# A change to a kernel

A Trainium2 kernel in raw Bass. Each change is traced through the code before it is run; then its result is given, and at the end why.

## The inputs

The reference program's inputs, by name, type and shape:

~~~text
x: float32 [6250, 256]
src: int32 [200000]
dst: int32 [200000]
L0_gnn_W1: float32 [256, 512]
L0_gnn_a_src1: float32 [4, 128]
L0_gnn_a_dst1: float32 [4, 128]
L0_gnn_b1: float32 [512]
L0_gnn_prelu_w: float32 []
L0_gnn_W2: float32 [512, 256]
L0_gnn_a_src2: float32 [1, 256]
L0_gnn_a_dst2: float32 [1, 256]
L0_gnn_b2: float32 [256]
L0_mix_wq: float32 [256, 256]
L0_mix_wk: float32 [256, 256]
L0_mix_wv: float32 [256, 256]
L0_mix_wo: float32 [256, 256]
L0_mix_bo: float32 [256]
L0_mix_ln_k_g: float32 [64]
L0_mix_ln_k_b: float32 [64]
L0_mix_ln_v_g: float32 [64]
L0_mix_ln_v_b: float32 [64]
L0_ffn_Wg: float32 [256, 8]
L0_ffn_bg: float32 [8]
L0_ffn_W1: float32 [8, 256, 1024]
L0_ffn_b1: float32 [8, 1024]
L0_ffn_W2: float32 [8, 1024, 256]
L0_ffn_b2: float32 [8, 256]
~~~

## The kernel

This version passes the check below. Parts that the changes do not touch are left out, as marked.

~~~python
from contextlib import ExitStack
import concourse.bass as bass
from concourse import mybir
ALU = mybir.AluOpType
ACT = mybir.ActivationFunctionType
F32 = mybir.dt.float32
I32 = mybir.dt.int32
BF16 = mybir.dt.bfloat16
AX_X = mybir.AxisListType.X
P = 128
N = 6250
D = 256
DK = D // P
NT = -(-N // P)
NP = NT * P
LAST = N - (NT - 1) * P
U = 7
TRIPS = NT // U
UPARTS = ((0, 4), (4, U))
assert TRIPS * U == NT
EDGES = 200000
TPS = 2
# ... lines 23 to 26 left out
HEADS1 = 4
F1 = 512
MIX_HEADS = 8
HD = 64
EPS = 1e-5
SLOPE = 0.2
# ... lines 33 to 37 left out
SP = SJ * P
CS = 10
# ... lines 40 to 42 left out
GROUP = 4
CGROUPS = CT // GROUP
BLOCK_ROW = 2 * TPS * P + 2
HALF_ROW = 264
ROW1 = 2 * HALF_ROW
ROW2 = HALF_ROW
# ... lines 49 to 53 left out
NEXP = 8
# ... lines 55 to 57 left out
class Memory:
    program = None
    def __init__(self, nc, ctx, stage):
        self.nc, self.ctx, self.stage = nc, ctx, stage
        self.sems = []
        self.starts = []
        Memory.program = Memory.program or ctx
    def sb(self, name, shape, dt=F32):
        return self.ctx.enter_context(self.nc.sbuf_tensor(f"{self.stage}_{name}", shape, dt))
    def ps(self, name, shape, dt=F32):
        return self.ctx.enter_context(self.nc.psum_tensor(f"{self.stage}_{name}", shape, dt))
    def swdge_sem(self, name):
        self.sems.append(self.program.enter_context(self.nc.semaphore(f"{self.stage}_{name}")))
        return self.sems[-1]
    def sem(self, name, starts=0):
        self.sems.append(self.ctx.enter_context(self.nc.semaphore(f"{self.stage}_{name}")))
        self.starts.append((self.sems[-1], starts))
        return self.sems[-1]
    def clear_semaphores(self):
        with self.nc.Block() as block:
            @block.sync
            def _(sp):
                for sem in self.sems:
                    sp.sem_clear(sem)
                for sem, starts in self.starts:
                    if starts:
                        sp.sem_inc(sem, starts)
def after(engine, sem, n):
    engine.wait_ge(sem, n + 1)
def part_of(j):
    return 0 if j < UPARTS[0][1] else 1
def spread(ap, axis, n):
    shape = list(ap.shape)
    return ap.unsqueeze(axis).to_broadcast(shape[:axis] + [n] + shape[axis:])
def by_head(ap, heads, f):
    parts = ap.shape[-1] // HALF_ROW
    of = ap.rearrange("p (a c) -> p a c", a=parts)[:, :, 0:heads * (f + 1)]
    return of.rearrange("p a (h f) -> p a h f", h=heads)
def constants(nc, k):
    with nc.sbuf_tensor("node_i", [P, NT], I32) as node_i, nc.sbuf_tensor("count_i", [P, P], I32) as count_i, nc.Block() as block:
        @block.gpsimd
        def _(pool):
            nc.gpsimd.memset(k["ident"][:, :], 0.0)
            nc.gpsimd.memset(k["ones"][:, :], 1.0)
            nc.gpsimd.memset(k["zeros"][:, :], 0.0)
            nc.gpsimd.iota(node_i[:, :], [[P, NT]], base=0, channel_multiplier=1)
            nc.gpsimd.iota(count_i[:, :], [[1, P]], base=0, channel_multiplier=0)
            pool.drain()
            nc.gpsimd.affine_select(out=k["ident"][:, :], in_=k["ident"][:, :], compare_op=ALU.not_equal, fill=1.0,
                                    base=0, pattern=[[-1, P]], channel_multiplier=1)
            nc.gpsimd.tensor_copy(k["node"][:, :], node_i[:, :])
            nc.gpsimd.tensor_copy(k["count"][:, :], count_i[:, :])
def first_pass(nc, k, d):
    with ExitStack() as ctx:
# ... lines 112 to 114 left out
        avec = m.sb("avec", [P, 2 * HEADS1, P])
        aprod = m.sb("aprod", [P, HEADS1, P])
# ... lines 117 to 125 left out
        h_out = m.sb("h_out", [P, U, ROW1])
# ... lines 127 to 160 left out
        pH = m.ps("pH", [P, 2, F1])
# ... lines 162 to 168 left out
        XPARTS = [(c, min(c + XP, NT)) for c in range(0, NT, XP)]
# ... lines 170 to 172 left out
        weights_in = m.sem("weights_in")
        weights_ready = m.sem("weights_ready")
        stats_done = m.sem("stats_done")
        root_done = m.sem("root_done")
        normed = m.sem("normed")
        turned = m.sem("turned")
        turned_out = m.sem("turned_out")
        multiplied = m.sem("multiplied")
        h_copied = m.sem("h_copied")
        a_copied = m.sem("a_copied")
        row_ready = m.sem("row_ready")
        tails_cleared = m.sem("tails_cleared")
# ... lines 185 to 205 left out
        with nc.Block() as block:
# ... lines 207 to 236 left out
                        sp.dma_start(d["h1"].rearrange("(t p) c -> p t c", p=P)[:, tiles, :], h_out[:, lo:hi, :]).then_inc(stored[s], 16)
# ... lines 238 to 243 left out
            def _(pool):
                nc.gpsimd.iota(window_i[:, :], [[1, NW]], base=1, channel_multiplier=0)
                pool.drain()
                nc.gpsimd.tensor_copy(window[:, :], window_i[:, :])
                pool.drain()
                pool.sem_inc(window_ready, 1)
                pool.wait_ge(run_row_ready, 1)
                pool.indirect_dma_start(run_i[:, :], None, d["dst"].rearrange("(r c) -> r c", c=C),
                                        bass.IndirectOffsetOnAxis(ap=row_i[:, 0:1], axis=0)).then_inc(run_in, 16)
                pool.wait_ge(walk_ready, 1)
                for j in range(SJ):
                    pool.indirect_dma_start(edges[:, j, :], None, d["edges"],
                                            bass.IndirectOffsetOnAxis(ap=etile_i[:, j:j + 1], axis=0)).then_inc(edges_in, 16)
# ... lines 257 to 286 left out
            def _(dve):
# ... lines 288 to 308 left out
                def attention_weights():
                    dve.wait_ge(weights_in, 16 * WLOADS)
                    for kk in range(DK):
                        for s in range(2):
                            nc.vector.tensor_tensor(aprod[:, :, :], w1[:, kk, :].rearrange("p (h f) -> p h f", f=P),
                                                    avec[:, s * HEADS1:(s + 1) * HEADS1, :], ALU.mult)
                            dve.drain()
                            nc.vector.tensor_reduce(wa[:, kk, s * HEADS1:(s + 1) * HEADS1], aprod[:, :, :], AX_X, ALU.add)
                            dve.drain()
                    dve.sem_inc(weights_ready, 1)
# ... lines 319 to 354 left out
                    nc.vector.tensor_scalar(diag[:, :], k["ident"][:, 0:NW], rowend[:, 0:1], None, ALU.mult).then_inc(ends_ready, 1)
# ... lines 356 to 404 left out
                def copy_table(q):
# ... lines 406 to 408 left out
                    to = (meta[:, 0, steps, :], meta[:, 1, steps, :], index[:, steps, :])[n]
# ... lines 410 to 434 left out
                    nc.vector.tensor_copy(k["attn1"][:, t, :], pA[:, t % 2, 0:2 * HEADS1]).then_inc(a_copied, 1)
# ... lines 436 to 440 left out
            def _(pe):
                def turn(t):
                    pe.wait_ge(normed, t + 1)
                    for kk in range(DK):
                        last = nc.tensor.transpose(pT[:, t % 2, kk * P:(kk + 1) * P], xn[:, t % U, kk * P:(kk + 1) * P],
                                                   k["ident"][:, :])
                    last.then_inc(turned, 1)
# ... lines 448 to 453 left out
                        nc.tensor.transpose(turned_w, at_window[:, :], k["ident"][:, :]).then_inc(windows_turned, 1)
# ... lines 455 to 487 left out
def walk_pass(nc, k, d, layer, H, A, F, attn, acc, table):
    HP = H // A
    FH = F // H
    OUT = HP * (FH + 2)
    WIDE = OUT + HP
    RS = 2 if H > 1 else 3
# ... lines 494 to 496 left out
    HA = H - 1 if H > 1 else H
    RK = H * (CT + 1)
    SPREAD = 3 * 2 * H
    AHEAD = RS * CS
# ... lines 501 to 504 left out
    with ExitStack() as ctx:
# ... lines 506 to 512 left out
        goal = m.sb("goal", [P, CS, 3, 2 * H], BF16)
# ... lines 514 to 532 left out
        if mixing:
# ... lines 534 to 558 left out
            pS = m.ps("pS", [P, 2, P])
# ... lines 560 to 585 left out
        peak = pC[:, 196:196 + RK]
# ... lines 587 to 594 left out
        rows_in = [m.swdge_sem(f"rows_in{r}") for r in range(RS)]
# ... lines 596 to 610 left out
        weights_ready = m.sem("weights_ready")
# ... lines 612 to 615 left out
        multiplied = m.sem("multiplied", starts=AHEAD)
# ... lines 617 to 647 left out
        with nc.Block() as block:
            @block.sync
            def _(sp):
# ... lines 651 to 658 left out
                def load_goals(n, i, r):
                    sp.wait_ge(tables_in[r % IS], tables_of(i, r))
                    sp.sem_inc(part_seen, 1)
                    at = windows_of(mybir.EngineType.SP, r)
                    for s in range(CS):
                        sp.dma_start(goal[:, s, :, :], target[:, at[s], :, :]).then_inc(goals_in, 16)
                def load_resets(n, r):
                    of = d["resets"].rearrange("s u w e -> (s u) (w e)")
# ... lines 667 to 674 left out
                def mix_loads():
# ... lines 676 to 681 left out
                    for s in range(2):
                        rows = slice(s * HD, (s + 1) * HD)
# ... lines 684 to 738 left out
            def _(pool):
                def gather(c, i, r):
                    pool.wait_ge(index_in[r % TS], index_of(i, r))
                    for s in range(CS):
                        pool.wait_ge(multiplied, c * CS + s + 1)
                        pool.sem_inc(index_seen, 1)
                        for t in range(s * TPS, (s + 1) * TPS):
                            pool.indirect_dma_start(ring[:, r % RS, t, :], None, table,
                                                    bass.IndirectOffsetOnAxis(ap=index[:, r % TS, t:t + 1], axis=0)).then_inc(rows_in[r % RS], 16)
                loop(gather)(pool)
            @block.scalar
            def _(act):
# ... lines 751 to 760 left out
                def scale(c, i, r, s):
                    act.wait_ge(weights_ready, c + 1)
                    for t in range(s * TPS, (s + 1) * TPS):
                        for h in range(HA):
                            at = h // HP * HALF_ROW + h % HP * (FH + 1)
# ... lines 766 to 786 left out
            def _(pe):
# ... lines 788 to 801 left out
                    nc.tensor.transpose(terms_t, best[:, :, :].rearrange("p h t -> p (h t)"), k["ident"][:, :]).then_inc(best_turned, 1)
# ... lines 803 to 805 left out
                    nc.tensor.matmul(ends_ahead, ahead_max[:, P - 1:P], k["ident"][0:RK, 0:RK], start=True, stop=True)
                    nc.tensor.matmul(ends_back, back_max[:, 0:1], k["ident"][0:RK, 0:RK], start=True, stop=True).then_inc(ends_out, 1)
# ... lines 808 to 873 left out
                    nc.tensor.transpose(peak, full_max[:, :], k["ident"][0:RK, 0:RK]).then_inc(peaks_turned, 1)
                def multiply(c, i, r, s):
# ... lines 876 to 915 left out
            def _(dve):
# ... lines 917 to 947 left out
                def normalise(t):
                    dve.wait_ge(rooted, t + 1)
                    nc.vector.reciprocal(srec[:, :], sroot[:, :])
                    dve.drain()
                    if t >= 1:
                        dve.wait_ge(sums_taken, t)
                    nc.vector.tensor_tensor(kvn[:, :].rearrange("p (h e) -> p h e", e=HD), pKV[:, :].rearrange("p (h e) -> p h e", e=HD),
                                            spread(srec[:, :], 2, HD), ALU.mult).then_inc(kv_normed, 1)
                def mean_of_outer():
# ... lines 957 to 959 left out
                        nc.vector.tensor_tensor(diag[:, :], pR[:, D + q * P:D + (q + 1) * P], k["ident"][:, :], ALU.mult)
# ... lines 961 to 971 left out
                    for q in range(2):
                        for s in range(2):
                            rows = slice(s * HD, (s + 1) * HD)
# ... lines 975 to 1013 left out
                def terms(n, i, r):
# ... lines 1015 to 1018 left out
                    own = terms_of(r).rearrange("p (t a) h -> p a h t", a=A)
# ... lines 1020 to 1067 left out
                def ratios(n, i, r):
# ... lines 1069 to 1071 left out
                    if HA < H:
                        at = HA // HP * HALF_ROW + HA % HP * (FH + 1) + FH
                        nc.vector.tensor_copy(weight_k, ring[:, r % RS, :, at])
                        dve.drain()
                def scale(c, i, r, g):
                    if HA < H:
                        at = HA // HP * HALF_ROW + HA % HP * (FH + 1)
                        rows = ring[:, r % RS, g * GROUP:(g + 1) * GROUP, at:at + FH]
                        nc.vector.tensor_tensor(rows, rows, spread(weight_k[:, g * GROUP:(g + 1) * GROUP], 2, FH), ALU.mult).then_inc(dve_scaled, 1)
                def add(c, i, r, s, w):
# ... lines 1082 to 1084 left out
                    to = acc[:, w, :, :]
# ... lines 1086 to 1096 left out
                def chunk(c, i, r):
# ... lines 1098 to 1101 left out
                    at = windows_of(mybir.EngineType.DVE, r)
# ... lines 1103 to 1136 left out
                    if n:
                        ratios(*n)
                        hits(*n, 0)
                        scale(*n, 0)
                    add(c, i, r, 8, at[8])
                    add(c, i, r, 9, at[9])
# ... lines 1143 to 1150 left out
                gaps(0, 0, 0)
                hits(0, 0, 0, 0)
                ratios(0, 0, 0)
# ... lines 1154 to 1206 stand in the diff
    with ExitStack() as ctx:
# ... lines 1208 to 1348 stand in the diff
        PICKS = 4
        base = m.sb("base", [P, 3, U, D])
        rows = m.sb("rows", [P, 3, U, ROW2])
# ... lines 1352 to 1360 left out
        wg = m.sb("wg", [P, DK, NEXP])
        bg = m.sb("bg", [P, NEXP])
# ... lines 1363 to 1370 left out
        valid = m.sb("valid", [P, NT])
        tri = m.sb("tri", [P, P])
        before = m.sb("before", [P, NT, NEXP])
        total = m.sb("total", [P, NT, NEXP])
# ... lines 1375 to 1387 left out
        empty = m.sb("empty", [P, TT])
        pT = m.ps("pT", [P, 2, 512])
        pG = m.ps("pG", [P, 2, 512])
# ... lines 1391 to 1396 stand in the diff
        self_weighed = m.sem("self_weighed")
        self_added = m.sem("self_added")
        x1_ready = m.sem("x1_ready")
# ... lines 1400 to 1415 left out
        gate_ready = m.sem("gate_ready")
        gate_stored = m.sem("gate_stored")
        m.clear_semaphores()
# ... lines 1419 to 1427 stand in the diff
                        sp.wait_ge(self_added, (g - 2) * U)
                        sp.wait_ge(y_ready, (g - 2) * U)
                        sp.wait_ge(x1_stored[g % 3], 16 * (g // 3))
                    sp.dma_start(base[:, g % 3, :, :], d["base"].rearrange("(t p) c -> p t c", p=P)[:, tiles, :]).then_inc(base_in[g % 3], 16)
                    sp.dma_start(rows[:, g % 3, :, :], d["h2"].rearrange("(t p) c -> p t c", p=P)[:, tiles, :]).then_inc(base_in[g % 3], 16)
                def store_x1(g):
                    sp.wait_ge(x1_ready, (g + 1) * U)
                    if g < TRIPS - 1:
# ... lines 1436 to 1439 left out
                                     base[:, g % 3, 0:U - 1, :]).then_inc(x1_stored[g % 3], 16)
                        sp.dma_start(d["out"][(NT - 1) * P:N, :], base[0:LAST, g % 3, U - 1, :]).then_inc(x1_stored[g % 3], 16)
                def store_y(g):
# ... lines 1443 to 1448 stand in the diff
                    if g >= 1:
                        store_y(g - 1)
                    if g + 2 < TRIPS:
                        load_rows(g + 2)
                store_y(TRIPS - 1)
                sp.wait_ge(gate_ready, 1)
                sp.dma_start(d["y"].rearrange("(t p) c -> p t c", p=P)[:, :, D:], gate[:, :, :]).then_inc(gate_stored, 16)
                for q in range(3):
                    sp.wait_ge(x1_stored[q], 16 * (len(range(q, TRIPS, 3)) + (q == (TRIPS - 1) % 3)))
                for q in range(2):
                    sp.wait_ge(y_stored[q], 16 * len(range(q, TRIPS, 2)))
                sp.wait_ge(gate_stored, 16)
            @block.gpsimd
            def _(pool):
                nc.gpsimd.memset(tri[:, :], 1.0)
                pool.drain()
                nc.gpsimd.affine_select(out=tri[:, :], in_=tri[:, :], compare_op=ALU.is_gt, fill=0.0,
                                        base=0, pattern=[[1, P]], channel_multiplier=-1)
                pool.drain()
                pool.sem_inc(tri_ready, 1)
                for t in range(NT):
                    g, j = t // U, t % U
                    pool.wait_ge(self_weighed, t + 1)
                    nc.gpsimd.tensor_tensor(base[:, g % 3, j, :], rows[:, g % 3, j, 0:D], base[:, g % 3, j, :], ALU.add).then_inc(self_added, 1)
            @block.scalar
            def _(act):
                def root(g):
                    tiles = slice(g * U, (g + 1) * U)
                    act.wait_ge(stats_done, g + 1)
                    nc.scalar.activation(half[:, tiles], var[:, tiles], ACT.Sqrt, bias=eps[:, 0:1]).then_inc(root_done, 1)
                def norm(t):
# ... lines 1480 to 1485 left out
                    nc.scalar.activation(y[:, g % 2, j, :], base[:, g % 3, j, :], ACT.Identity, bias=shift[:, t:t + 1],
                                         scale=rstd[:, t:t + 1]).then_inc(y_ready, 1)
                def copy_turned(t):
# ... lines 1489 to 1491 left out
                    nc.scalar.copy(yT[:, t % 2, :, :].rearrange("p k n -> p (k n)"), pT[:, t % 2, 0:D]).then_inc(yT_ready, 1)
                def weigh(t):
                    g, j = t // U, t % U
# ... lines 1495 to 1500 stand in the diff
                for g in range(TRIPS):
                    norm(g * U)
                    norm(g * U + 1)
                    for j in range(U):
                        copy_turned(g * U + j)
                        if j + 2 < U:
                            norm(g * U + j + 2)
                        if g + 2 < TRIPS:
                            weigh((g + 2) * U + j)
                        if j == 2 and g + 1 < TRIPS:
                            root(g + 1)
                act.wait_ge(gap_ready, 1)
                nc.scalar.activation(best[:, :], best[:, :], ACT.Exp).then_inc(gap_done, 1)
            @block.tensor
            def _(pe):
                pe.wait_ge(loads_in, 48)
                def turn(t):
                    g, j = t // U, t % U
                    pe.wait_ge(y_ready, t + 1)
                    if t >= 2:
                        pe.wait_ge(yT_ready, t - 1)
                    for kk in range(DK):
                        last = nc.tensor.transpose(pT[:, t % 2, kk * P:(kk + 1) * P], y[:, g % 2, j, kk * P:(kk + 1) * P], k["ident"][:, :])
                    last.then_inc(y_turned, 1)
# ... lines 1525 to 1547 left out
            def _(dve):
                nc.vector.memset(eps[:, :], EPS)
                nc.vector.memset(ones_row[:, :], 1.0)
                def residual(g):
# ... lines 1552 to 1554 left out
                        nc.vector.scalar_tensor_tensor(out=base[:, g % 3, j, :], in0=acc[:, t, 0, 0:D], scalar=k["rdenom"][:, t, 0:1],
                                                       in1=base[:, g % 3, j, :], op0=ALU.mult, op1=ALU.add).then_inc(x1_ready, 1)
# ... lines 1557 to 1562 left out
                    nc.vector.tensor_tensor(half[:, tiles], stats[:, tiles, 1], stats[:, tiles, 4], ALU.subtract)
# ... lines 1564 to 1574 left out
                    nc.vector.scalar_tensor_tensor(out=shift[:, tiles], in0=mean[:, tiles], scalar=-0.5, in1=rstd[:, tiles],
                                                   op0=ALU.mult, op1=ALU.mult).then_inc(scale_ready, 1)
                def keep_logits(g):
# ... lines 1578 to 1583 stand in the diff
                for g in range(1, TRIPS):
                    residual(g)
# ... lines 1586 to 1588 left out
                keep_logits(TRIPS - 2)
                keep_logits(TRIPS - 1)
# ... lines 1591 to 1593 left out
                for s, to in enumerate((first, second)):
                    nc.vector.tensor_reduce(top[:, s, :], logits[:, :, :], AX_X, ALU.max)
                    dve.drain()
                    nc.vector.tensor_tensor(code[:, :, :], logits[:, :, :], spread(top[:, s, :], 2, NEXP), ALU.is_equal)
                    dve.drain()
                    nc.vector.tensor_tensor(code[:, :, :], code[:, :, :], spread(rank8[:, :], 1, NT), ALU.mult)
# ... lines 1600 to 1608 left out
                nc.vector.tensor_tensor(best[:, :], top[:, 1, :], top[:, 0, :], ALU.subtract).then_inc(gap_ready, 1)
                nc.vector.tensor_tensor(work[:, :, :], first[:, :, :], second[:, :, :], ALU.add)
                dve.drain()
                nc.vector.tensor_tensor(work[:, :, :], work[:, :, :], spread(valid[:, :], 2, NEXP), ALU.mult).then_inc(chosen, 1)
# ... lines 1613 to 1698 left out
def expert_pass(nc, k, d):
    HC = HID // P
    SX = 6
    SZ = 2
    with ExitStack() as ctx:
        m = Memory(nc, ctx, "expert")
        w1 = m.sb("w1", [P, NEXP, DK, HID])
        w2 = m.sb("w2", [P, NEXP, HC, D])
        b1 = m.sb("b1", [P, NEXP, HC])
        b2 = m.sb("b2", [P, NEXP, D])
        xin = m.sb("xin", [P, SX, YROW])
        total = m.sb("total", [P, SZ, D])
# ... lines 1711 to 1715 left out
        pH = m.ps("pH", [P, 2, 512])
        pG = m.ps("pG", [P, HC, P])
        pO = m.ps("pO", [P, 2, 512])
        bias_in = m.sem("bias_in")
        weights_in = [m.sem(f"weights_in{e}") for e in range(NEXP)]
        experts_in = m.sem("experts_in")
        x_in = [m.swdge_sem(f"x_in{j}") for j in range(SX)]
        x_turned = m.sem("x_turned")
# ... lines 1724 to 1733 left out
        m.clear_semaphores()
        with nc.Block() as block:
            @block.sync
            def _(sp):
                sp.dma_start(b1[:, :, :], d["fb1_t"]).then_inc(bias_in, 16)
                for e in range(NEXP):
                    if e == 1:
                        sp.wait_ge(x_turned, 2)
                    if e >= 2:
                        sp.wait_ge(weights_in[e - 1], 32)
                        sp.sem_inc(experts_in, 1)
                    sp.dma_start(w1[:, e, :, :], d["fw1"][e].rearrange("(k p) h -> p k h", p=P)).then_inc(weights_in[e], 16)
                    sp.dma_start(w2[:, e, :, :], d["fw2"][e].rearrange("(c p) o -> p c o", p=P)).then_inc(weights_in[e], 16)
                    if e == 0:
                        sp.dma_start(b2[:, :, :], d["fb2"].partition_broadcast(P)).then_inc(bias_in, 16)
                        sp.wait_ge(weights_in[e], 32)
                        sp.sem_inc(experts_in, 1)
                sp.wait_ge(weights_in[NEXP - 1], 32)
                sp.sem_inc(experts_in, 1)
            @block.gpsimd
            def _(pool):
                def gather_tokens(t):
                    if t >= SX:
                        pool.wait_ge(x_turned, t - SX + 1)
                        pool.wait_ge(total_ready, t - SX + 1)
                    pool.indirect_dma_start(xin[:, t % SX, :], None, d["y"],
                                            bass.IndirectOffsetOnAxis(ap=k["token_in"][:, t:t + 1], axis=0)).then_inc(x_in[t % SX], 16)
                def gather_totals(t):
                    if t >= 1:
                        pool.wait_ge(total_stored[(t - 1) % SZ], 16 * ((t - 1) // SZ + 1))
                    pool.indirect_dma_start(total[:, t % SZ, :], None, d["out"],
                                            bass.IndirectOffsetOnAxis(ap=k["token_in"][:, t:t + 1], axis=0)).then_inc(total_in[t % SZ], 16)
                def scatter_totals(t):
                    pool.wait_ge(total_ready, t + 1)
                    pool.indirect_dma_start(d["out"], bass.IndirectOffsetOnAxis(ap=k["token_out"][:, t:t + 1], axis=0),
                                            total[:, t % SZ, :], None, bounds_check=N - 1, oob_is_err=False).then_inc(total_stored[t % SZ], 16)
# ... lines 1770 to 1779 left out
            def _(act):
                act.wait_ge(bias_in, 32)
                for t in range(TT):
                    e = act.value_load(k["expert"][0:1, t:t + 1], min_val=0, max_val=NEXP - 1)
                    act.wait_ge(pre_turned, t + 1)
                    if t >= 1:
                        act.wait_ge(down_done, t)
                    for c in range(HC):
                        nc.scalar.activation(hT[:, c, :], pG[:, c, :], ACT.Gelu, bias=b1[:, e, c:c + 1]).then_inc(h_ready, 1)
            @block.vector
            def _(dve):
                dve.wait_ge(bias_in, 32)
                def copy_tokens(t):
                    dve.wait_ge(x_turned, t + 1)
# ... lines 1794 to 1825 left out
            def _(pe):
# ... lines 1827 to 1831 left out
                        last = nc.tensor.transpose(pX[:, kk * P:(kk + 1) * P], xin[:, t % SX, kk * P:(kk + 1) * P], k["ident"][:, :])
# ... lines 1833 to 1845 left out
                def turn(t):
                    pe.wait_ge(pre_ready, t + 1)
                    for c in range(HC):
                        last = nc.tensor.transpose(pG[:, c, :], pre[:, c * P:(c + 1) * P], k["ident"][:, :])
                    last.then_inc(pre_turned, 1)
# ... lines 1851 to 1870 left out
def build_program(nc, d, until=99):
    with ExitStack() as ctx:
        Memory.program = ctx
        m = Memory(nc, ctx, "all")
        k = dict(
            ident=m.sb("ident", [P, P]), ones=m.sb("ones", [P, P]), zeros=m.sb("zeros", [P, 1]),
            node=m.sb("node", [P, NT]), count=m.sb("count", [P, P]),
            attn1=m.sb("attn1", [P, NT, 2 * HEADS1]), attn2=m.sb("attn2", [P, NT, 2]))
        def scratch(name, shape, dt=F32):
            return nc.dram_tensor(f"s_{name}", shape, dt, kind="Internal").ap()
        d["h1"] = scratch("h1", [NP, ROW1])
        d["h2"] = scratch("h2", [NP, ROW2])
# ... lines 1883 to 1892 left out
        first_pass(nc, k, d)
        with nc.sbuf_tensor("acc1", [P, NT, 2, 2 * P + 4], F32) as acc:
# ... lines 1895 to 1908 stand in the diff
    import numpy as np
    g = {n: np.asarray(v) for n, v in inputs.items()}
    dst, src = g["dst"].astype(np.int32, copy=False), g["src"].astype(np.int32, copy=False)
# ... lines 1912 to 1914 left out
    block = TPS * P
    edges = np.concatenate([dst_ext[0:EP:block, None], dst_ext[1:EP + 1].reshape(BLOCKS, block),
                            dst_ext[block + 1::block, None], src_pad.reshape(BLOCKS, block)], axis=1)
    valid = np.ones((P, NT), np.float32)
    valid[LAST:, NT - 1] = 0.0
    c = np.ascontiguousarray
    return {
        "x": np.concatenate([g["x"], np.zeros((NP - N, D), np.float32)]),
        "dst": c(dst_ext[1:EP + 1]), "edges": c(edges), "valid": valid,
# ... lines 1924 to 1944 left out
~~~

## The check

Each version is built for the chip and then run in the instruction-level simulator with its race detector on. The run must end, and the outputs must be finite and agree with the reference within bounds. A version can fail by a data race, a semaphore race, a deadlock, NaN or inf, wrong values, a read of memory that it has not written, or a refusal by the build. The simulator fills memory that was never written with NaN and refuses most reads of bytes that still belong to an earlier tile.

## Change 1, to the kernel above

~~~diff
--- before.py
+++ after.py
@@ -1154,53 +1154,48 @@
                 scale(0, 0, 0, 0)
                 dve.wait_ge(acc_cleared, 1)
                 loop(chunk)(dve)
-def self_weights(nc, k, layer, H, A, F, attn, acc):
-    with ExitStack() as ctx:
-        m = Memory(nc, ctx, f"share{layer}")
-        total = m.sb("total", [P, NT, H])
-        peak = m.sb("peak", [P, NT, H])
-        some = m.sb("some", [P, NT, H])
-        logit = m.sb("logit", [P, NT, H])
-        own = m.sb("own", [P, NT, H])
-        logit_ready = m.sem("logit_ready")
-        own_ready = m.sem("own_ready")
-        m.clear_semaphores()
-        with nc.Block() as block:
-            @block.vector
-            def _(dve):
-                def leaky(ap):
-                    nc.vector.scalar_tensor_tensor(out=ap, in0=ap, scalar=SLOPE, in1=ap, op0=ALU.mult, op1=ALU.max)
-                source, goal = attn[:, :, 0:H], attn[:, :, H:2 * H]
-                HP, FH = H // A, F // H
-                for h in range(H):
-                    at = h % HP * (FH + 1) + FH
-                    nc.vector.tensor_copy(total[:, :, h], acc[:, :, h // HP, at])
-                    nc.vector.tensor_copy(peak[:, :, h], acc[:, :, h // HP, HP * (FH + 1) + h % HP])
-                dve.drain()
-                nc.vector.tensor_scalar(some[:, :, :], total[:, :, :], 0.0, None, ALU.is_gt)
-                nc.vector.tensor_tensor(peak[:, :, :], peak[:, :, :], source, ALU.subtract)
-                nc.vector.tensor_tensor(logit[:, :, :], source, goal, ALU.add)
-                dve.drain()
-                nc.vector.tensor_tensor(peak[:, :, :], peak[:, :, :], some[:, :, :], ALU.mult)
-                leaky(logit[:, :, :])
-                dve.drain()
-                nc.vector.tensor_tensor(peak[:, :, :], peak[:, :, :], source, ALU.add)
-                dve.drain()
-                nc.vector.tensor_tensor(peak[:, :, :], peak[:, :, :], goal, ALU.add)
-                dve.drain()
-                leaky(peak[:, :, :])
-                dve.drain()
-                nc.vector.tensor_tensor(logit[:, :, :], logit[:, :, :], peak[:, :, :], ALU.subtract).then_inc(logit_ready, 1)
-                dve.wait_ge(own_ready, 1)
-                nc.vector.tensor_tensor(total[:, :, :], total[:, :, :], own[:, :, :], ALU.add)
-                dve.drain()
-                nc.vector.reciprocal(k["rdenom"][:, :, 0:H], total[:, :, :])
-                dve.drain()
-                nc.vector.tensor_tensor(k["self_share"][:, :, 0:H], own[:, :, :], k["rdenom"][:, :, 0:H], ALU.mult)
-            @block.scalar
-            def _(act):
-                act.wait_ge(logit_ready, 1)
-                nc.scalar.activation(own[:, :, :], logit[:, :, :], ACT.Exp).then_inc(own_ready, 1)
+class SelfWeights:
+    def __init__(self, m, H):
+        self.total, self.peak, self.some, self.logit, self.own = (
+            m.sb(f"share_{n}", [P, NT, H]) for n in ("total", "peak", "some", "logit", "own"))
+        self.logit_ready = m.sem("logit_ready")
+        self.own_ready = m.sem("own_ready")
+        self.share_ready = m.sem("share_ready")
+    def on_vector(self, nc, dve, k, H, A, F, attn, acc):
+        total, peak, some, logit, own = self.total, self.peak, self.some, self.logit, self.own
+        def leaky(ap):
+            nc.vector.scalar_tensor_tensor(out=ap, in0=ap, scalar=SLOPE, in1=ap, op0=ALU.mult, op1=ALU.max)
+        source, goal = attn[:, :, 0:H], attn[:, :, H:2 * H]
+        HP, FH = H // A, F // H
+        for h in range(H):
+            at = h % HP * (FH + 1) + FH
+            nc.vector.tensor_copy(total[:, :, h], acc[:, :, h // HP, at])
+            nc.vector.tensor_copy(peak[:, :, h], acc[:, :, h // HP, HP * (FH + 1) + h % HP])
+        dve.drain()
+        nc.vector.tensor_scalar(some[:, :, :], total[:, :, :], 0.0, None, ALU.is_gt)
+        nc.vector.tensor_tensor(peak[:, :, :], peak[:, :, :], source, ALU.subtract)
+        nc.vector.tensor_tensor(logit[:, :, :], source, goal, ALU.add)
+        dve.drain()
+        nc.vector.tensor_tensor(peak[:, :, :], peak[:, :, :], some[:, :, :], ALU.mult)
+        leaky(logit[:, :, :])
+        dve.drain()
+        nc.vector.tensor_tensor(peak[:, :, :], peak[:, :, :], source, ALU.add)
+        dve.drain()
+        nc.vector.tensor_tensor(peak[:, :, :], peak[:, :, :], goal, ALU.add)
+        dve.drain()
+        leaky(peak[:, :, :])
+        dve.drain()
+        nc.vector.tensor_tensor(logit[:, :, :], logit[:, :, :], peak[:, :, :], ALU.subtract).then_inc(self.logit_ready, 1)
+        dve.wait_ge(self.own_ready, 1)
+        nc.vector.tensor_tensor(total[:, :, :], total[:, :, :], own[:, :, :], ALU.add)
+        dve.drain()
+        nc.vector.reciprocal(k["rdenom"][:, :, 0:H], total[:, :, :])
+        dve.drain()
+        nc.vector.tensor_tensor(k["self_share"][:, :, 0:H], own[:, :, :], k["rdenom"][:, :, 0:H], ALU.mult).then_inc(self.share_ready, 1)
+        dve.drain()
+    def on_scalar(self, nc, act):
+        act.wait_ge(self.logit_ready, 1)
+        nc.scalar.activation(self.own[:, :, :], self.logit[:, :, :], ACT.Exp).then_inc(self.own_ready, 1)
 def finish_layer1(nc, k, d, acc):
     NB = F1 // P
     HP = HEADS1 // 2
@@ -1208,141 +1203,150 @@
         m = Memory(nc, ctx, "finish1")
         w2 = m.sb("w2", [P, NB, D + 2])
         avec = m.sb("avec", [P, 2, D])
-        aprod = m.sb("aprod", [P, NB, D])
+        aprod = m.sb("aprod", [P, 2, NB, D])
         bias = m.sb("bias", [P, F1])
         slope = m.sb("slope", [P, 1])
-        rows = m.sb("rows", [P, U, ROW1])
+        rows = m.sb("rows", [P, 2, U, ROW1])
         own = m.sb("own", [P, 2, NB, P])
         norm = m.sb("norm", [P, 2, NB, P])
-        pos = m.sb("pos", [P, 2, NB, P])
-        neg = m.sb("neg", [P, 2, NB, P])
         z = m.sb("z", [P, 2, NB, P])
-        h_out = m.sb("h_out", [P, U, ROW2])
+        h_out = m.sb("h_out", [P, 2, U, ROW2])
         pS = m.ps("pS", [P, 2, 512])
         pH = m.ps("pH", [P, 2, 512])
+        share = SelfWeights(m, HEADS1)
         weights_in = m.sem("weights_in")
         weights_ready = m.sem("weights_ready")
+        bias_in = m.sem("bias_in")
+        tails_cleared = m.sem("tails_cleared")
         rows_in = [m.sem("rows_in0"), m.sem("rows_in1")]
-        normed = m.sem("normed", starts=1)
-        turned = m.sem("turned", starts=1)
-        pos_ready = m.sem("pos_ready", starts=1)
-        z_ready = m.sem("z_ready", starts=1)
-        multiplied = m.sem("multiplied", starts=1)
-        h_copied = m.sem("h_copied", starts=1)
+        own_weighed = m.sem("own_weighed")
+        own_added = m.sem("own_added")
+        normed = m.sem("normed")
+        turned = m.sem("turned")
+        z_ready = m.sem("z_ready")
+        multiplied = m.sem("multiplied")
+        h_copied = m.sem("h_copied")
         h_stored = [m.sem("h_stored0"), m.sem("h_stored1")]
-        h_free = [m.sem("h_free0", starts=1), m.sem("h_free1", starts=1)]
         m.clear_semaphores()
         with nc.Block() as block:
             @block.sync
             def _(sp):
-                loads = [(w2[:, :, 0:D], d["w2"].rearrange("(b p) c -> p b c", p=P)), (avec[:, 0:1, :], d["a_src2"].partition_broadcast(P)),
-                         (avec[:, 1:2, :], d["a_dst2"].partition_broadcast(P)), (slope[:, :], d["prelu_w"].partition_broadcast(P)),
-                         (bias[:, :], d["b1"].partition_broadcast(P))]
-                for to, of in loads:
+                def load_rows(g):
+                    for s, (lo, hi) in enumerate(UPARTS):
+                        if g >= 2:
+                            sp.wait_ge(own_weighed, (g - 2) * U + hi)
+                        sp.dma_start(rows[:, g % 2, lo:hi, :], d["h1"].rearrange("(t p) c -> p t c", p=P)[:, g * U + lo:g * U + hi, :]
+                                     ).then_inc(rows_in[s], 16)
+                for to, of in ((bias[:, :], d["b1"].partition_broadcast(P)), (slope[:, :], d["prelu_w"].partition_broadcast(P))):
+                    sp.dma_start(to, of).then_inc(bias_in, 16)
+                load_rows(0)
+                for to, of in ((w2[:, :, 0:D], d["w2"].rearrange("(b p) c -> p b c", p=P)), (avec[:, 0:1, :], d["a_src2"].partition_broadcast(P)),
+                               (avec[:, 1:2, :], d["a_dst2"].partition_broadcast(P))):
                     sp.dma_start(to, of).then_inc(weights_in, 16)
-                def load_rows(i, s):
-                    lo, hi = UPARTS[s]
-                    sp.dma_start(rows[:, lo:hi, :], d["h1"].rearrange("(t p) c -> p t c", p=P)[:, bass.ds(i * U + lo, hi - lo), :]
-                                 ).then_inc(rows_in[s], 16)
-                load_rows(0, 0)
-                load_rows(0, 1)
-                def trip(i, more):
+                load_rows(1)
+                for g in range(TRIPS):
                     for s, (lo, hi) in enumerate(UPARTS):
-                        after(sp, h_copied, i * U + hi)
-                        sp.dma_start(d["h2"].rearrange("(t p) c -> p t c", p=P)[:, bass.ds(i * U + lo, hi - lo), :],
-                                     h_out[:, lo:hi, :]).then_inc(h_stored[s], 16)
-                        if more:
-                            load_rows(i + 1, s)
-                        sp.wait_ge(h_stored[s], 16 * (i + 1))
-                        sp.sem_inc(h_free[s], 1)
-                with sp.Fori(0, TRIPS - 1) as i:
-                    trip(i, True)
-                trip(TRIPS - 1, False)
+                        sp.wait_ge(h_copied, g * U + hi)
+                        sp.dma_start(d["h2"].rearrange("(t p) c -> p t c", p=P)[:, g * U + lo:g * U + hi, :],
+                                     h_out[:, g % 2, lo:hi, :]).then_inc(h_stored[s], 16)
+                    if g + 2 < TRIPS:
+                        load_rows(g + 2)
+                for s in range(2):
+                    sp.wait_ge(h_stored[s], 16 * TRIPS)
+            @block.gpsimd
+            def _(pool):
+                for t in range(NT):
+                    pool.wait_ge(own_weighed, t + 1)
+                    nc.gpsimd.tensor_tensor(own[:, t % 2, :, :].rearrange("p h f -> p (h f)"), own[:, t % 2, :, :].rearrange("p h f -> p (h f)"),
+                                            bias[:, :], ALU.add).then_inc(own_added, 1)
             @block.vector
             def _(dve):
-                nc.vector.memset(h_out[:, :, D + 1:], 0.0)
-                dve.wait_ge(weights_in, 16 * 5)
-                for s in range(2):
-                    nc.vector.tensor_tensor(aprod[:, :, :], w2[:, :, 0:D], spread(avec[:, s, :], 1, NB), ALU.mult)
-                    dve.drain()
-                    nc.vector.tensor_reduce(w2[:, :, D + s], aprod[:, :, :], AX_X, ALU.add)
-                    dve.drain()
-                nc.vector.tensor_scalar(slope[:, :], slope[:, :], -1.0, None, ALU.mult)
-                dve.drain()
-                dve.sem_inc(weights_ready, 1)
-                def add_own(i, t, j):
-                    dve.wait_ge(rows_in[part_of(j)], 16 * (i + 1))
+                def normalise(t):
+                    if t >= 2:
+                        dve.wait_ge(turned, t - 1)
+                    dve.wait_ge(own_added, t + 1)
+                    for h in range(HEADS1):
+                        at = h % HP * (P + 1)
+                        last = nc.vector.scalar_tensor_tensor(out=norm[:, t % 2, h, :], in0=acc[:, t, h // HP, at:at + P],
+                                                              scalar=k["rdenom"][:, t, h:h + 1], in1=own[:, t % 2, h, :],
+                                                              op0=ALU.mult, op1=ALU.add)
+                    last.then_inc(normed, 1)
+                def attention_weights():
+                    dve.wait_ge(weights_in, 16 * 3)
+                    for s in range(2):
+                        nc.vector.tensor_tensor(aprod[:, s, :, :], w2[:, :, 0:D], spread(avec[:, s, :], 1, NB), ALU.mult)
+                    dve.drain()
+                    for s in range(2):
+                        nc.vector.tensor_reduce(w2[:, :, D + s], aprod[:, s, :, :], AX_X, ALU.add)
+                    dve.drain()
+                    dve.sem_inc(weights_ready, 1)
+                nc.vector.memset(h_out[:, :, :, D + 1:], 0.0).then_inc(tails_cleared, 1)
+                share.on_vector(nc, dve, k, HEADS1, 2, F1, k["attn1"], acc)
+                dve.wait_ge(bias_in, 32)
+                normalise(0)
+                attention_weights()
+                for t in range(1, NT):
+                    normalise(t)
+            @block.scalar
+            def _(act):
+                share.on_scalar(nc, act)
+                act.wait_ge(bias_in, 32)
+                act.wait_ge(tails_cleared, 1)
+                def weigh_own(t):
+                    g, j = t // U, t % U
+                    if j in (0, UPARTS[0][1]):
+                        act.wait_ge(rows_in[part_of(j)], 16 * (g + 1))
+                    if t >= 2:
+                        act.wait_ge(normed, t - 1)
                     for h in range(HEADS1):
                         at = h // HP * HALF_ROW + h % HP * (P + 1)
-                        nc.vector.scalar_tensor_tensor(out=own[:, j % 2, h, :], in0=rows[:, j, at:at + P], scalar=k["self_share"][:, bass.ds(t, 1), h],
-                                                       in1=bias[:, h * P:(h + 1) * P], op0=ALU.mult, op1=ALU.add)
-                def normalise(i, t, j):
-                    b = j % 2
-                    after(dve, turned, i * U + max(j - 1, 0))
-                    for h in range(HEADS1):
-                        at = h % HP * (P + 1)
-                        last = nc.vector.scalar_tensor_tensor(out=norm[:, b, h, :], in0=acc[:, t, h // HP, at:at + P],
-                                                              scalar=k["rdenom"][:, bass.ds(t, 1), h], in1=own[:, b, h, :],
-                                                              op0=ALU.mult, op1=ALU.add)
-                    last.then_inc(normed, 1)
-                def prelu(i, t, j):
-                    after(dve, pos_ready, t + 1)
-                    after(dve, multiplied, i * U + max(j - 1, 0))
-                    nc.vector.scalar_tensor_tensor(out=z[:, j % 2, :, :], in0=neg[:, j % 2, :, :], scalar=slope[:, 0:1],
-                                                   in1=pos[:, j % 2, :, :], op0=ALU.mult, op1=ALU.add).then_inc(z_ready, 1)
-                with dve.Fori(0, TRIPS) as i:
-                    for j in range(U):
-                        t = i * U + j
-                        if j == 0:
-                            add_own(i, t, 0)
-                        dve.drain()
-                        normalise(i, t, j)
-                        if j + 1 < U:
-                            add_own(i, t + 1, j + 1)
-                        if j:
-                            prelu(i, t - 1, j - 1)
-                    prelu(i, i * U + U - 1, U - 1)
-            @block.scalar
-            def _(act):
-                act.wait_ge(weights_ready, 1)
-                def parts(i, t, j):
-                    after(act, turned, t + 1)
-                    after(act, z_ready, i * U + max(j - 1, 0))
-                    of = pS[:, j % 2, :].rearrange("p (b n) -> p b n", n=P)
-                    nc.scalar.activation(pos[:, j % 2, :, :], of, ACT.Relu)
-                    nc.scalar.activation(neg[:, j % 2, :, :], of, ACT.Relu, scale=-1.0).then_inc(pos_ready, 1)
-                def copy_out(i, t, j):
-                    after(act, multiplied, t + 1)
-                    act.wait_ge(h_free[part_of(j)], i + 1)
-                    nc.scalar.copy(k["attn2"][:, t, :], pH[:, j % 2, D:D + 2])
-                    nc.scalar.copy(h_out[:, j, 0:D + 1], pH[:, j % 2, 0:D + 1]).then_inc(h_copied, 1)
-                with act.Fori(0, TRIPS) as i:
-                    for j in range(U):
-                        parts(i, i * U + j, j)
-                        if j:
-                            copy_out(i, i * U + j - 1, j - 1)
-                    copy_out(i, i * U + U - 1, U - 1)
+                        last = nc.scalar.activation(own[:, t % 2, h, :], rows[:, g % 2, j, at:at + P], ACT.Copy, scale=k["self_share"][:, t, h:h + 1])
+                    last.then_inc(own_weighed, 1)
+                def prelu(t):
+                    act.wait_ge(turned, t + 1)
+                    if t >= 2:
+                        act.wait_ge(multiplied, t - 1)
+                    nc.scalar.activation(z[:, t % 2, :, :].rearrange("p b n -> p (b n)"), pS[:, t % 2, :], ACT.Prelu,
+                                         alpha=slope[:, 0:1]).then_inc(z_ready, 1)
+                def copy_out(t):
+                    g, j = t // U, t % U
+                    act.wait_ge(multiplied, t + 1)
+                    if g >= 2 and j in (0, UPARTS[0][1]):
+                        act.wait_ge(h_stored[part_of(j)], 16 * (g - 1))
+                    nc.scalar.copy(k["attn2"][:, t, :], pH[:, t % 2, D:D + 2])
+                    nc.scalar.copy(h_out[:, g % 2, j, 0:D + 1], pH[:, t % 2, 0:D + 1]).then_inc(h_copied, 1)
+                act.wait_ge(share.share_ready, 1)
+                weigh_own(0)
+                weigh_own(1)
+                for t in range(NT):
+                    prelu(t)
+                    if t + 2 < NT:
+                        weigh_own(t + 2)
+                    if t >= 1:
+                        copy_out(t - 1)
+                copy_out(NT - 1)
             @block.tensor
             def _(pe):
+                def turn(t):
+                    pe.wait_ge(normed, t + 1)
+                    if t >= 2:
+                        pe.wait_ge(z_ready, t - 1)
+                    for b in range(NB):
+                        last = nc.tensor.transpose(pS[:, t % 2, b * P:(b + 1) * P], norm[:, t % 2, b, :], k["ident"][:, :])
+                    last.then_inc(turned, 1)
+                def multiply(t):
+                    pe.wait_ge(z_ready, t + 1)
+                    if t >= 2:
+                        pe.wait_ge(h_copied, t - 1)
+                    for b in range(NB):
+                        last = nc.tensor.matmul(pH[:, t % 2, 0:D + 2], z[:, t % 2, b, :], w2[:, b, :], start=(b == 0), stop=(b == NB - 1))
+                    last.then_inc(multiplied, 1)
+                turn(0)
                 pe.wait_ge(weights_ready, 1)
-                def turn(i, t, j):
-                    after(pe, normed, t + 1)
-                    after(pe, pos_ready, i * U + max(j - 1, 0))
-                    for b in range(NB):
-                        last = nc.tensor.transpose(pS[:, j % 2, b * P:(b + 1) * P], norm[:, j % 2, b, :], k["ident"][:, :])
-                    last.then_inc(turned, 1)
-                def multiply(i, t, j):
-                    after(pe, z_ready, t + 1)
-                    after(pe, h_copied, i * U + max(j - 1, 0))
-                    for b in range(NB):
-                        last = nc.tensor.matmul(pH[:, j % 2, 0:D + 2], z[:, j % 2, b, :], w2[:, b, :], start=(b == 0), stop=(b == NB - 1))
-                    last.then_inc(multiplied, 1)
-                with pe.Fori(0, TRIPS) as i:
-                    for j in range(U):
-                        turn(i, i * U + j, j)
-                        if j:
-                            multiply(i, i * U + j - 1, j - 1)
-                    multiply(i, i * U + U - 1, U - 1)
+                for t in range(NT):
+                    if t + 1 < NT:
+                        turn(t + 1)
+                    multiply(t)
 def finish_layer2(nc, k, d, acc):
     with ExitStack() as ctx:
         m = Memory(nc, ctx, "finish2")
@@ -1391,6 +1395,7 @@
         pB = m.ps("pB", [P, 512])
         pC = m.ps("pC", [P, 512])
         pI = m.ps("pI", [P, 512])
+        share = SelfWeights(m, 1)
         loads_in = m.sem("loads_in")
         tri_ready = m.sem("tri_ready")
         base_in = [m.sem(f"base_in{q}") for q in range(3)]
@@ -1419,9 +1424,6 @@
         with nc.Block() as block:
             @block.sync
             def _(sp):
-                sp.dma_start(wg[:, :, :], d["wg"].rearrange("(k p) e -> p k e", p=P)).then_inc(loads_in, 16)
-                sp.dma_start(bg[:, :], d["bg"].partition_broadcast(P)).then_inc(loads_in, 16)
-                sp.dma_start(valid[:, :], d["valid"]).then_inc(loads_in, 16)
                 def load_rows(g):
                     tiles = slice(g * U, (g + 1) * U)
                     if g >= 3:
@@ -1443,6 +1445,9 @@
                     sp.wait_ge(y_ready, (g + 1) * U)
                     sp.dma_start(d["y"].rearrange("(t p) c -> p t c", p=P)[:, g * U:(g + 1) * U, 0:D], y[:, g % 2, :, :]).then_inc(y_stored[g % 2], 16)
                 load_rows(0)
+                sp.dma_start(wg[:, :, :], d["wg"].rearrange("(k p) e -> p k e", p=P)).then_inc(loads_in, 16)
+                sp.dma_start(bg[:, :], d["bg"].partition_broadcast(P)).then_inc(loads_in, 16)
+                sp.dma_start(valid[:, :], d["valid"]).then_inc(loads_in, 16)
                 load_rows(1)
                 for g in range(TRIPS):
                     store_x1(g)
@@ -1495,6 +1500,8 @@
                     act.wait_ge(base_in[g % 3], 32 * (g // 3 + 1))
                     row = rows[:, g % 3, j, 0:D]
                     nc.scalar.activation(row, row, ACT.Copy, scale=k["self_share"][:, t, 0:1]).then_inc(self_weighed, 1)
+                share.on_scalar(nc, act)
+                act.wait_ge(share.share_ready, 1)
                 for t in range(2 * U):
                     weigh(t)
                 root(0)
@@ -1578,6 +1585,7 @@
                     dve.wait_ge(gated, (g + 1) * U)
                     nc.vector.tensor_tensor(logits[:, g * U:(g + 1) * U, :], pG[:, g % 2, 0:U * NEXP].rearrange("p (t e) -> p t e", e=NEXP),
                                             spread(bg[:, :], 1, U), ALU.add).then_inc(logits_ready, 1)
+                share.on_vector(nc, dve, k, 1, 1, D, k["attn2"], acc)
                 residual(0)
                 scales(0)
                 dve.wait_ge(loads_in, 48)
@@ -1895,14 +1903,12 @@
             walk_pass(nc, k, d, 1, HEADS1, 2, F1, k["attn1"], acc, d["h1"])
             with nc.sbuf_tensor("self_share1", [P, NT, HEADS1], F32) as share, nc.sbuf_tensor("rdenom1", [P, NT, HEADS1], F32) as rdenom:
                 k.update(self_share=share, rdenom=rdenom)
-                self_weights(nc, k, 1, HEADS1, 2, F1, k["attn1"], acc)
                 finish_layer1(nc, k, d, acc)
         k.update(self_share=m.sb("self_share2", [P, NT, 1]), rdenom=m.sb("rdenom2", [P, NT, 1]),
                  token_in=m.sb("token_in", [P, TT], I32), token_out=m.sb("token_out", [P, TT], I32),
                  mix_weight=m.sb("mix_weight", [P, 2, NT]), expert=m.sb("expert", [1, TT], I32))
         with nc.sbuf_tensor("acc2", [P, NT, 1, D + 2], F32) as acc:
             walk_pass(nc, k, d, 2, 1, 1, D, k["attn2"], acc, d["h2"])
-            self_weights(nc, k, 2, 1, 1, D, k["attn2"], acc)
             finish_layer2(nc, k, d, acc)
         expert_pass(nc, k, d)
 def lay_out(inputs):
~~~

### Trace

1. The diff in order.
 - `self_weights` becomes `SelfWeights`: same arithmetic, no Block or clearing of its own, new semaphore `share_ready`.
 - `finish_layer1` buffers: `aprod`, `rows`, `h_out` double; `pos`, `neg` go; `bias_in`, `tails_cleared`, `own_weighed`, `own_added` are added; `h_free` and the start values go.
 - Its SP stream: static loop, two row groups loaded ahead, stores with no wait between them.
 - Its Pool stream: new bias add into `own`. Its DVE stream: share, `normalise`, attention weights. Its ACT stream: `weigh_own`, `prelu`, `copy_out`. Its PE stream: static loop.
 - `finish_layer2`: `SelfWeights(m, 1)`, gate loads moved after `load_rows(0)`, calls to `on_scalar` and `on_vector`.
 - `build_program`: the two `self_weights` calls go.

2. The share. The DVE writes `logit`, increments `logit_ready`; ACT waits for 1, writes `own`, increments `own_ready`; the DVE waits for 1 and goes on. `rdenom` is followed by a drain and then `self_share`, whose write increments `share_ready`; a drain follows. `normalise` and `residual` read `rdenom` on the DVE after these drains, and ACT reads `self_share` after `act.wait_ge(share.share_ready, 1)`. In both stages the object is created before `m.clear_semaphores()`, so its semaphores join the cleared list. The lost Block boundary is replaced.

3. Space in `finish_layer1`, per partition: `acc1` 49·2·260·4 = 101920; `rows` 2·7·528·4 = 29568; `h_out` 14784; `own`, `norm`, `z` 12288; `w2` 4128; `avec` 2048; `aprod` 8192; `bias` 2048; share 3920; `self_share1` and `rdenom1` 1568; named constants about 3.7 KB. That is about 184 KB, well under 208 KiB. Four PSUM banks serve `pS` and `pH`. No space problem shows in the printed allocations.

4. `own`, slot t%2. ACT writes it in `weigh_own(t)`, Pool adds `bias`, the DVE reads it in `normalise(t)`. For t = 2 ACT waits `normed >= 1`, so `normalise(0)` has read slot 0; for t = 48 it waits for 47, so `normalise(46)` has. Does Pool read `bias` before it lands, having no wait on `bias_in`? ACT waits `bias_in >= 32` before its first `own_weighed`, and 32 is the whole total of the two loads, so the order reaches Pool through `own_weighed`. No PSUM operand is on Pool.

5. PSUM and the rings. `turn(t)` waits `z_ready >= t - 1`, so `prelu(t-2)` has read bank t%2 of `pS`. `multiply(t)` waits `h_copied >= t - 1`, so `copy_out(t-2)` has read bank t%2 of `pH`. `normalise(t)` waits `turned >= t - 1` before rewriting `norm`; `prelu(t)` waits `multiplied >= t - 1` before rewriting `z`. Start order: DVE `normalise(0)`, PE `turn(0)`, DVE weights, PE `turn(1)`, ACT `prelu(0)`, PE `multiply(0)`. At t = 12 ACT wants rows of group 2, which SP loads after the stores of group 0, needing `h_copied` 7; `copy_out(6)` ran at t = 7. No cycle.

6. `ACT.Prelu` with `alpha=slope[:, 0:1]`: the old value was relu(x) minus slope·relu(-x), which is slope·x below zero; the sign flip of `slope` goes with it. The Trainium skill's page "ScalarE activation tables: per-element evaluation and per-set limits" describes Prelu picking a slope per side and allows scale, bias or alpha as the selected operand. Whether the builder takes a pointer there is not shown in the kernel; no failure can be argued from it.

7. Row loads. `load_rows(g)` issues, for each part s, a DMA with `.then_inc(rows_in[s], 16)`, and its only wait is under `if g >= 2`. SP runs `load_rows(0)`, five further `dma_start` instructions at most, then `load_rows(1)`, with no wait between. So `rows_in[0]` has two DMAs in flight: group 0 tiles 0-3 into slot 0, group 1 tiles 7-10 into slot 1. Each adds 16, in sixteen separate increments.

8. ACT in `weigh_own(0)` does `act.wait_ge(rows_in[part_of(j)], 16 * (g + 1))`, which is `rows_in[0] >= 16`. Can only group 0's increments meet it? Suppose ten SDMA engines have finished both DMAs' shares: the count is 20 while six engines still owe group 0. The Trainium skill's page "DMA: Bandwidth & Descriptors" says that the engines finish independently and that two DMAs in flight on one semaphore can pass such a wait before the first has landed. Sharing the SP queue gives order per SDMA engine only, not over all sixteen.

9. Is something else holding group 1 back? SP has no wait on `rows_in`, `own_weighed` or `weights_in` between the two calls. ACT first has to wait for `share_ready`, which is a matter of time, not an order with the DMA. `rows_in[1]` has the same fault: `rows_in[1] >= 16` at t = 4 can be met by group 1's tiles 11-13. In the old code `load_rows(i + 1, s)` came after `h_copied` for trip i, hence after that part's rows had been waited for: one DMA at a time per semaphore. `finish_layer2` keeps `base_in[g % 3]`, a semaphore per slot. The double buffer here was indexed by g % 2 but the semaphores by part only.

10. A middle trip: `load_rows(2)` part 0 waits `own_weighed >= 4`, long before group 1's rows need have landed, so groups 1 and 2 overlap on the same semaphore when ACT waits for 32.

11. Stores have the same pattern. SP issues the stores of g = 0 and g = 1 on `h_stored[0]` without waiting for the first. `copy_out(14)` waits `h_stored[0] >= 16`, and both stores can contribute. The final `16 * TRIPS` is a full total and is sound.

12. `finish_layer2`: the three gate loads still total 48 on `loads_in`, moved only in order, and the waits for 48 stay.

13. Weighing: the data rings, PSUM and bias hold. The first fault met is the wait `rows_in[0] >= 16` with group 0 and group 1 outstanding together, present on every run because SP issues both without a wait. The values in the simulator may well be right, but the wait can be met by different increments. The forecast is a semaphore race reported by the detector.

Verdict before the run: it fails with a semaphore race (chance of passing: 7 in 100).

### Result

The version failed with a semaphore race.

~~~text
SemaphoreRace: Activation (I-49737) waits for semaphore $181 finish1_rows_in0 >= 16, which can be met by SP (I-49238) (incremented it to 16) and also by SP (I-49243) (incremented it to 32): on hardware the wait may pass after either.
~~~

## Trying a fix

Steps 7 to 9 found this: Activation's `finish1_rows_in0 >= 16` can be met by SP I-49238 (to 16) or I-49243 (to 32), because slots share one semaphore per part. Step 11's `h_stored` shares one semaphore per part in the same way. Each slot and part needs its own semaphore.

~~~diff
--- before.py
+++ after.py
@@ -1219,5 +1219,5 @@
         bias_in = m.sem("bias_in")
         tails_cleared = m.sem("tails_cleared")
-        rows_in = [m.sem("rows_in0"), m.sem("rows_in1")]
+        rows_in = [[m.sem(f"rows_in{q}_{s}") for s in range(2)] for q in range(2)]
         own_weighed = m.sem("own_weighed")
         own_added = m.sem("own_added")
@@ -1227,5 +1227,5 @@
         multiplied = m.sem("multiplied")
         h_copied = m.sem("h_copied")
-        h_stored = [m.sem("h_stored0"), m.sem("h_stored1")]
+        h_stored = [[m.sem(f"h_stored{q}_{s}") for s in range(2)] for q in range(2)]
         m.clear_semaphores()
         with nc.Block() as block:
@@ -1237,5 +1237,5 @@
                             sp.wait_ge(own_weighed, (g - 2) * U + hi)
                         sp.dma_start(rows[:, g % 2, lo:hi, :], d["h1"].rearrange("(t p) c -> p t c", p=P)[:, g * U + lo:g * U + hi, :]
-                                     ).then_inc(rows_in[s], 16)
+                                     ).then_inc(rows_in[g % 2][s], 16)
                 for to, of in ((bias[:, :], d["b1"].partition_broadcast(P)), (slope[:, :], d["prelu_w"].partition_broadcast(P))):
                     sp.dma_start(to, of).then_inc(bias_in, 16)
@@ -1249,9 +1249,10 @@
                         sp.wait_ge(h_copied, g * U + hi)
                         sp.dma_start(d["h2"].rearrange("(t p) c -> p t c", p=P)[:, g * U + lo:g * U + hi, :],
-                                     h_out[:, g % 2, lo:hi, :]).then_inc(h_stored[s], 16)
+                                     h_out[:, g % 2, lo:hi, :]).then_inc(h_stored[g % 2][s], 16)
                     if g + 2 < TRIPS:
                         load_rows(g + 2)
-                for s in range(2):
-                    sp.wait_ge(h_stored[s], 16 * TRIPS)
+                for q in range(2):
+                    for s in range(2):
+                        sp.wait_ge(h_stored[q][s], 16 * len(range(q, TRIPS, 2)))
             @block.gpsimd
             def _(pool):
@@ -1296,5 +1297,5 @@
                     g, j = t // U, t % U
                     if j in (0, UPARTS[0][1]):
-                        act.wait_ge(rows_in[part_of(j)], 16 * (g + 1))
+                        act.wait_ge(rows_in[g % 2][part_of(j)], 16 * (g // 2 + 1))
                     if t >= 2:
                         act.wait_ge(normed, t - 1)
@@ -1313,5 +1314,5 @@
                     act.wait_ge(multiplied, t + 1)
                     if g >= 2 and j in (0, UPARTS[0][1]):
-                        act.wait_ge(h_stored[part_of(j)], 16 * (g - 1))
+                        act.wait_ge(h_stored[g % 2][part_of(j)], 16 * (g // 2))
                     nc.scalar.copy(k["attn2"][:, t, :], pH[:, t % 2, D:D + 2])
                     nc.scalar.copy(h_out[:, g % 2, j, 0:D + 1], pH[:, t % 2, 0:D + 1]).then_inc(h_copied, 1)
~~~

A later load on one semaphore follows `own_weighed`, hence ACT's wait for the earlier load; a later store follows `h_copied`, hence ACT's wait for the earlier store. The final totals are four stores on slot 0 and three on slot 1, 64 and 48. Four more semaphores are cleared and no memory is added. The main risk is another fault in the rewritten streams, `ACT.Prelu` or the second layer, that the first message hid. Chance of passing: 84 in 100.

The patched version stopped with an error in the simulator.

~~~text
NotImplementedError: the simulator doesn't model ACTIVATE function Prelu
~~~

### A second try, on top of the first

The rows semaphore race is no longer reported; the first fault appears cured, and a second fault that it hid now shows. The simulator does not model `Prelu`, the function that the change put in ACT's `prelu(t)`; step 6 had left its support open. The old code used two `Relu` activations: with slope w, relu(x) minus w times relu(-x) equals x above zero and w times x below it, for any w. The repair must supply that value with modelled instructions. `Relu` on ACT fills `pos` and `neg`, and the DVE combines them with the negated slope. One DVE `max` over x and w times x would need w at most 1 and two PSUM inputs, so it is not used. Only this line of the change is undone; its rings and own-row streams stay.

~~~diff
--- before.py
+++ after.py
@@ -1210,4 +1210,6 @@
         own = m.sb("own", [P, 2, NB, P])
         norm = m.sb("norm", [P, 2, NB, P])
+        pos = m.sb("pos", [P, 2, NB, P])
+        neg = m.sb("neg", [P, 2, NB, P])
         z = m.sb("z", [P, 2, NB, P])
         h_out = m.sb("h_out", [P, 2, U, ROW2])
@@ -1224,4 +1226,5 @@
         normed = m.sem("normed")
         turned = m.sem("turned")
+        pos_ready = m.sem("pos_ready")
         z_ready = m.sem("z_ready")
         multiplied = m.sem("multiplied")
@@ -1284,9 +1287,18 @@
                 nc.vector.memset(h_out[:, :, :, D + 1:], 0.0).then_inc(tails_cleared, 1)
                 share.on_vector(nc, dve, k, HEADS1, 2, F1, k["attn1"], acc)
+                def prelu(t):
+                    dve.wait_ge(pos_ready, t + 1)
+                    if t >= 2:
+                        dve.wait_ge(multiplied, t - 1)
+                    nc.vector.scalar_tensor_tensor(out=z[:, t % 2, :, :], in0=neg[:, t % 2, :, :], scalar=slope[:, 0:1],
+                                                   in1=pos[:, t % 2, :, :], op0=ALU.mult, op1=ALU.add).then_inc(z_ready, 1)
                 dve.wait_ge(bias_in, 32)
+                nc.vector.tensor_scalar(slope[:, :], slope[:, :], -1.0, None, ALU.mult)
                 normalise(0)
                 attention_weights()
                 for t in range(1, NT):
                     normalise(t)
+                    prelu(t - 1)
+                prelu(NT - 1)
             @block.scalar
             def _(act):
@@ -1304,10 +1316,11 @@
                         last = nc.scalar.activation(own[:, t % 2, h, :], rows[:, g % 2, j, at:at + P], ACT.Copy, scale=k["self_share"][:, t, h:h + 1])
                     last.then_inc(own_weighed, 1)
-                def prelu(t):
+                def parts(t):
                     act.wait_ge(turned, t + 1)
                     if t >= 2:
-                        act.wait_ge(multiplied, t - 1)
-                    nc.scalar.activation(z[:, t % 2, :, :].rearrange("p b n -> p (b n)"), pS[:, t % 2, :], ACT.Prelu,
-                                         alpha=slope[:, 0:1]).then_inc(z_ready, 1)
+                        act.wait_ge(z_ready, t - 1)
+                    of = pS[:, t % 2, :].rearrange("p (b n) -> p b n", n=P)
+                    nc.scalar.activation(pos[:, t % 2, :, :], of, ACT.Relu)
+                    nc.scalar.activation(neg[:, t % 2, :, :], of, ACT.Relu, scale=-1.0).then_inc(pos_ready, 1)
                 def copy_out(t):
                     g, j = t // U, t % U
@@ -1321,5 +1334,5 @@
                 weigh_own(1)
                 for t in range(NT):
-                    prelu(t)
+                    parts(t)
                     if t + 2 < NT:
                         weigh_own(t + 2)
~~~

`parts(t)` waits until the DVE has read its slot, and `z_ready` now follows ACT's reads of `pS`, so PE's waits still hold. The drains in `attention_weights` precede the first use of the negated slope. `normalise(t)` before `prelu(t - 1)` closes no cycle with PE. The two buffers add 8192 bytes per partition to about 184 KB, within 208 KiB. What remains is a fault in code after the first `Prelu`, such as the second layer, which neither run had shown clean. Chance of passing: 86 in 100.

The patched version passed the check.

The last run confirms that the patched version passes; it was not run on a chip. The slot semaphores cure the race, with no added order. The split of `h_stored` was tested only together with that of `rows_in`. "Only this line of the change is undone" is too narrow: `pos`, `neg`, the DVE combine and the negated `slope` return too. One-instruction `Prelu` on ACT is given up.

## Why change 1 failed

The rule is in the Trainium skill's DMA page: engines finish independently, and with two DMAs on one semaphore a wait may pass before the first has landed. A chip could read stale rows.

The old kernel issued `load_rows(i + 1, s)` only after `h_copied` for that part of trip i, so its rows had already been waited for and read.

The second stop has another rule, taken from the tool's message: the check can pass only a version whose activation functions the simulator models. `Prelu` is not one of them, so that stop says nothing of the order or of the values on a chip. Before the change, two `Relu` activations and a DVE combine kept these lines clear of it.

The trace in hindsight. The forecast was right, by the true cause; steps 7 and 8 decided it.

Step 10 is false: "part 0 waits `own_weighed >= 4`, long before group 1's rows need have landed, so groups 1 and 2 overlap". SP first waits `h_copied >= 7`; ACT runs `weigh_own(7)`, with its wait for 32, at t = 5, before `copy_out(6)` at t = 7. Part 0 of group 1 has then landed. Only part 1 can overlap, since `weigh_own(11)` comes at t = 9.

Step 1's "stores with no wait between them" is false as written: SP waits on `h_copied` before each store. What is missing is a wait on `h_stored` between them.

No run reported step 11's `h_stored` wait; the patched version changes it to one on `h_stored[g % 2][s]`. Step 6's builder doubt closes: the version built with the pointer `alpha`, as it reached the simulator. It left open a question that the second run answered: the simulator does not model `Prelu`, so the change could not have passed even without the race. Prelu's values stay open, and the patched version no longer uses it.

To carry over. When a load or store ring is deepened to two slots, check for each wait on a DMA semaphore that every increment it does not count is ordered after that wait, or after the increments it counts. A semaphore per slot gives this where the slot's next DMA is issued only after the wait for its last one. When a change brings in a new activation function, check also that the simulator models it.
